# A change to a kernel

A Trainium2 kernel in raw Bass. Each change is traced through the code before it is run; then its result is given, and at the end why.

## The inputs

From the reference program:

~~~python
kernel_name = 'mk_xattn_ffn_d4_seqx_r8_7de162'
~~~

The reference program's inputs, by name, type and shape:

~~~text
x: float32 [16, 64, 256]
ctx_2048: float32 [16, 64, 256]
L0_xattn_w: float32 [256]
L0_xattn_u: float32 [256]
L0_ffn_W_gate: float32 [16, 256]
L0_ffn_W_qkv: float32 [768, 256]
L1_xattn_wq: float32 [256, 256]
L1_xattn_bq: float32 [256]
L1_xattn_wkv: float32 [512, 256]
L1_xattn_bkv: float32 [512]
L1_xattn_wp: float32 [256, 256]
L1_xattn_bp: float32 [256]
L1_ffn_input2: float32 [256, 256]
L1_ffn_scale: float32 []
L1_ffn_scale1: float32 []
L2_ffn_w_gate_up: float32 [2048, 256]
L2_ffn_w_proj: float32 [256, 1024]
L3_ffn_gate_w: float32 [8, 256]
L3_ffn_w1: float32 [8, 896, 256]
L3_ffn_w2: float32 [8, 256, 896]
L3_ffn_w3: float32 [8, 896, 256]
~~~

## The kernel

This version passes the check below. Parts that the changes do not touch are left out, as marked.

~~~python
from contextlib import ExitStack
import concourse.bass as bass
from concourse import mybir
F32 = mybir.dt.float32
BF16 = mybir.dt.bfloat16
I32 = mybir.dt.int32
U32 = mybir.dt.uint32
ALU = mybir.AluOpType
ACT = mybir.ActivationFunctionType
AX = mybir.AxisListType
P = 128
B, T, D = 16, 64, 256
N = B * T
NT = N // P
# ... lines 15 to 22 left out
UNITS = N // DH
# ... lines 24 to 34 left out
SLOTS = (2 * N + E8 * (P - 1)) // P
ROWS8 = 2 * N + SLOTS * P
STAGES = 8
# ... lines 38 to 40 left out
    def link(self, ins):
        self.n = self.n + 1
        ins.then_inc(self.sem, 1)
        self.eng.wait_ge(self.sem, self.n)
def program(nc, x, ctx_2048, ctx_channels, L0_xattn_w, L0_xattn_u, L0_ffn_W_gate, L0_ffn_W_qkv, L1_xattn_wq, L1_xattn_bq,
            L1_xattn_wkv, L1_xattn_bkv, L1_xattn_wp, L1_xattn_bp, L1_ffn_input2, L1_ffn_scale, L1_ffn_scale1,
            L2_ffn_w_gate_up, L2_ffn_w_proj, L3_ffn_gate_w, L3_ffn_experts, out):
    with ExitStack() as ctx:
# ... lines 49 to 58 left out
        X = sb("X", [P, NT * D])
        XN = sb("XN", [P, NT * D])
# ... lines 61 to 90 left out
        def ps(b, lo=0, hi=512):
            return bank[b // 2][:, 512 * (b % 2) + lo:512 * (b % 2) + hi]
        C = carve(NT * D)
        CT = carve(KC, N)
        XT = carve(KC, N)
# ... lines 96 to 114 left out
        x_done = sem("residual_tiles_done")
        s_out = sem("out_stored")
        s_turn, s_turned = sem("turned_in_psum"), sem("turned_ready")
        TURN = {n: 2 * KC * j for j, n in enumerate(("wkv", "att0", "att1", "att1out", "tern", "moe"))}
# ... lines 119 to 124 left out
        DEC, O, G, A, E, A2, E2, EV2, PS_, QS_, EV, DEN, NUM = ([carve(N + 4) for _ in range(KC)] for _ in range(13))
        wqs = carve(4, 4)
        top[0] = after_raw
        QT = carve(KC, N)
# ... lines 129 to 132 left out
        KT = wide[:, 0:KC * N].rearrange("p (a b) -> p a b", a=KC)
        V = wide[:, KC * N:KC * N + NT * D].rearrange("p (a b) -> p a b", a=NT)
        wide_at = [KC * N + NT * D]
# ... lines 136 to 160 left out
        cpart = [carve(N * D // P, dt=BF16, at=N * D // P // 2 * j) for j in range(3)]
        crest = carve(N * D // P // 2, at=N * D // P // 2 * 3)
        qpart = [carve(N * D // P, dt=BF16) for j in range(3)]
        qrest = [carve(D) for _ in range(2)]
        PT5 = [carve(N) for j in range(4)]
        f8a, f8b = carve(N), carve(N)
        q1T = carve(KC, N, dt=BF16)
# ... lines 168 to 172 left out
        q1 = wide[:, 2 * N:3 * N].bitcast(BF16)
# ... lines 174 to 176 left out
        OALL = [wide[:, N * (2 + j):N * (3 + j)].rearrange("p (q d) -> p q d", d=D) for j in range(2)]
        NUM5 = [wide[:, at + D * j:at + D * j + D] for at in (4 * N, 0) for j in range(2)]
        DEN5 = [wide[:, at + 2 * D + D * j:at + 3 * D + D * j] for at in (4 * N, 0) for j in range(2)]
# ... lines 180 to 206 left out
        XT6 = carve(KC, N)
        x6rest = carve(KC, N)
        x6 = [carve(KC, N, dt=BF16) for _ in range(3)]
# ... lines 210 to 222 left out
        XT8 = wide[:, 0:KC * N].rearrange("p (c t) -> p c t", c=KC)
        at8 = [KC * N]
# ... lines 225 to 235 left out
        cnt_b = small(NT * E8 // 2).bitcast(BF16)
        before = small(P // 2).bitcast(BF16)
        onesb = small(P // 2).bitcast(BF16)
# ... lines 239 to 245 left out
        weight8 = sb("weight8", [P, 2, NT])
# ... lines 247 to 253 left out
        YG = region[:, 0:2 * NT * D].rearrange("p (k t d) -> p k t d", k=2, t=NT)
# ... lines 255 to 265 left out
        xn_dram = nc.dram_tensor("norm_rows", (N, D), F32, kind="Internal").ap()
        ys_dram = nc.dram_tensor("choice_results", (ROWS8, D), F32, kind="Internal").ap()
        s_moe = Signals("moe_")
        def tile_stats(e, s, i):
            e.wait_ge(x_done, NT * (s - 1) + i + 1)
            e.bn_stats(stats[:, 6 * i:6 * i + 6], X[:, D * i:D * i + D])
        def vec_norm(e, ch, s, first=0):
            if s and s != 5:
                e.wait_ge(x_done, NT * s)
            for i in range(first, NT):
                if s == 5:
                    e.wait_ge(x_done, NT * (s - 1) + i + 1)
                last = e.bn_stats(stats[:, 6 * i:6 * i + 6], X[:, D * i:D * i + D])
# ... lines 279 to 284 left out
        def norm_tiles(e, s, lo, hi):
            e.wait_ge(s_rstd, NT * s + hi)
            for i in range(lo, hi):
                e.tensor_scalar(XN[:, D * i:D * i + D], X[:, D * i:D * i + D], meanvar[:, 2 * i:2 * i + 1],
                                rstd[:, i:i + 1], ALU.subtract, ALU.mult).then_inc(s_xn, 1)
        def norm_variance(e, ch, s, lo, hi, first=None):
            for i in range(lo if first is None else first, hi):
                last = e.bn_stats(stats[:, 6 * i:6 * i + 6], X[:, D * i:D * i + D])
# ... lines 293 to 300 left out
        def quantise(e, ch, src, dst, sc):
            ch.link(e.tensor_reduce(sc[:, 0:1], src, AX.X, ALU.max, apply_absolute_value=True))
# ... lines 303 to 333 left out
        def pool_attention(e, ch, s):
# ... lines 335 to 354 left out
            else:
# ... lines 356 to 369 left out
                for i in range(NT):
                    xi = X[:, D * i:D * i + D]
                    e.tensor_tensor(xi, xi, bprow, ALU.add).then_inc(s_att["bias_added"], 1)
        def pe_attention(e, s, token_to_channel, turn_half, project_half):
# ... lines 374 to 388 left out
            def key_value(i):
# ... lines 390 to 394 left out
                if i == 0:
                    e.wait_ge(s_turned, TURN["att0"] + KC)
                    e.wait_ge(x_done, NT)
# ... lines 398 to 501 left out
        def act_attention(e, ch, s, leave, turned, leave_half):
# ... lines 503 to 514 left out
            def key_T(i):
# ... lines 516 to 518 left out
                e.activation(kTs, ps(4 + i % 2, 320, 320 + P), ACT.Copy).then_inc(s_att["key_T_ready"], 1)
            def probs(i):
# ... lines 521 to 523 left out
                e.activation(PR[i % 2], SS[i % 2], ACT.Exp, scale=HD ** -0.5).then_inc(s_att["probs_ready"], 1)
            def value_blocks(i):
# ... lines 526 to 535 left out
                for b in range(2):
                    for h2 in range(2):
# ... lines 538 to 543 left out
                        last = e.activation(dst, src, ACT.Copy)
                last.then_inc(s_att["value_blocks"], 1)
            def probs_T(i):
# ... lines 547 to 549 left out
                e.activation(PT[:, 0:512], bank[1][:, 0:512], ACT.Copy).then_inc(s_att["probs_T_scalar"], 1)
# ... lines 551 to 580 left out
        def vec_attention(e, ch, s):
            def quantise_norm(lo, hi):
                norm_tiles(e, 2, lo, hi)
                e.wait_ge(s_xn, 2 * NT + hi)
                amax, scale, inv = (gate[:, j, lo:hi] for j in range(3))
                half = XN[:, D * lo:D * hi]
                ch.link(e.tensor_reduce(amax, half.rearrange("p (t d) -> p t d", d=D), AX.X, ALU.max,
                                        apply_absolute_value=True))
                ch.link(e.tensor_scalar(scale, amax, 1.0 / 127.0, 1e-8, ALU.mult, ALU.max))
                ch.link(e.reciprocal(inv, scale))
                for i in range(lo, hi):
                    xi = XN[:, D * i:D * i + D]
                    last = e.tensor_scalar(xi, xi, inv[:, i - lo:i - lo + 1], 127.0, ALU.mult, ALU.min)
                ch.link(last)
                ch.link(e.tensor_scalar(half, half, -127.0, MAGIC, ALU.max, ALU.add))
                for i in range(lo, hi):
                    xi = XN[:, D * i:D * i + D]
                    e.tensor_scalar(xi, xi, MAGIC, scale[:, i - lo:i - lo + 1], ALU.subtract, ALU.mult)\
                        .then_inc(s_att["norm_quantised"], 1)
            def select(i):
# ... lines 601 to 608 left out
                e.tensor_reduce(nmx[:, 0:1], lg, AX.X, ALU.max, negate=True).then_inc(s_att["gates_read"], 1)
# ... lines 610 to 612 left out
                ch.link(e.tensor_reduce(gate[:, 5, 1:2], gate[:, 1, :], AX.X, ALU.max))
# ... lines 614 to 622 left out
                ch.link(e.tensor_reduce(SEL[:, i, :].rearrange("p (s d) -> p s d", d=HD),
                                        tmp.rearrange("p (s h d) -> p s d h", h=H, d=HD), AX.X, ALU.add))
                e.tensor_scalar(SEL[:, i, HD:2 * HD], SEL[:, i, HD:2 * HD], gate[:, 5, 2:3], None, ALU.mult).then_inc(s_att["kv_selected"], 1)
            def shift(i):
# ... lines 627 to 630 left out
                ch.link(e.tensor_reduce(gate[:, 6, :], src, AX.X, ALU.max))
# ... lines 632 to 640 left out
            def normalise(i):
# ... lines 642 to 645 left out
                if s == 0:
# ... lines 647 to 650 left out
                    xi = X[:, D * i:D * i + D]
                    e.tensor_tensor(xi, xi, dst, ALU.add).then_inc(x_done, 1)
# ... lines 653 to 658 left out
            for t in range(NT + 5):
# ... lines 660 to 671 left out
                if s == 0 and t == NT:
                    e.wait_ge(x_done, NT + 4)
# ... lines 674 to 676 left out
                if s == 0 and t == NT + 3:
                    e.wait_ge(x_done, 2 * NT)
# ... lines 679 to 681 left out
        def vec_middle(e, ch):
# ... lines 683 to 685 left out
            def variance(s, lo, hi):
                e.wait_ge(x_done, NT * (s - 1) + hi)
                norm_variance(e, ch, s, lo, hi, first=hi - 1)
            def add_attention(lo, hi):
                e.wait_ge(s_att["bias_added"], NT)
                for i in range(lo, hi):
                    e.wait_ge(s_att["projected"], i + 2 - i % 2)
                    xi = X[:, D * i:D * i + D]
                    e.tensor_tensor(xi, xi, ps(i // 2, D * (i % 2), D * (i % 2) + D), ALU.add).then_inc(x_done, 1)
                    stats_behind(3, i, lo)
                variance(3, lo, hi)
            def add_f8(lo, hi):
                for i in range(lo, hi):
                    e.wait_ge(s_f8["projected"], i + 2 - i % 2)
                    xi = X[:, D * i:D * i + D]
                    e.scalar_tensor_tensor(xi, ps(i // 2, D * (i % 2), D * (i % 2) + D), fsc[:, 4:5], xi,
                                           ALU.mult, ALU.add).then_inc(x_done, 1)
                    stats_behind(4, i, lo)
                variance(4, lo, hi)
            def round_half(hf):
                cols = slice(N * hf, N * hf + N)
# ... lines 707 to 729 left out
        def pe_f8(e):
            for hf in range(2):
# ... lines 732 to 740 left out
                e.wait_ge(x_done, 2 * NT + 4 * hf + 4)
# ... lines 742 to 746 left out
        def act_f8(e):
            def turned_f8(hf):
                for c in range(KC):
                    g = KC * hf + c
                    e.wait_ge(s_f8["turned_in_psum"], g + 1)
                    e.activation(q1T[:, c, 512 * hf:512 * hf + 512], ps(4 + g).bitcast(BF16)[:, 0:512], ACT.Copy).then_inc(s_f8["turned_ready"], 1)
# ... lines 753 to 757 left out
            e.activation(VT1[:, :, :, DH:2 * DH], ident[:, 0:1].broadcast_to([P, KC * (UNITS + 1) * DH]).rearrange(
                "p (c u k) -> p c u k", c=KC, k=DH), ACT.Copy, bias=1.0, scale=0.0)
            e.activation(VT1[:, :, UNITS, 0:DH], ident[:, 0:KC * DH].rearrange("p (c k) -> p c k", c=KC), ACT.Copy,
                         bias=1.0, scale=0.0).then_inc(s_chan["value_columns"], 1)
            e.wait_ge(s_loaded["ctxT"], 16)
            e.activation(VT1[:, :, 0:UNITS, 0:DH], CT.rearrange("p c (u k) -> p c u k", k=DH), ACT.Copy)\
# ... lines 764 to 833 left out
        def values_in(e, i):
            e.wait_ge(s_chan[f"values_stored{i % 2}"], 16 * (i // 2 + 1))
            if i >= SETS:
                e.wait_ge(x_done, 4 * NT + i - SETS + 1)
# ... lines 838 to 841 left out
        def pool_context_part(e, ch, h_, step):
            half = N * D // P // 2
# ... lines 844 to 862 left out
        def act_blanks(e, stacks, signal):
            for s in stacks:
                rows = s[64:P, :, :].rearrange("p u d -> p (u d)").bitcast(F32)
                last = e.activation(rows, ident[64:P, 0:1].broadcast_to([P - 64, STACK]), ACT.Copy, scale=0.0)
# ... lines 867 to 875 left out
        def score_bank(what, n):
            return ps(SCORE_BANKS[TURNS.index((what, n)) % len(SCORE_BANKS)])
        def turned_maxima(i):
            return score_bank("maxima", i)[0:TU * KC, 0:P]
        def bank_free(e, what, n):
            turn = TURNS.index((what, n)) - len(SCORE_BANKS)
# ... lines 882 to 889 left out
        def pe_channel(e):
            e.wait_ge(x_done, 3 * NT + 4)
# ... lines 892 to 910 left out
            def scores_T(w):
                i = w // TP5
                if w == 0:
                    e.wait_ge(x_done, 4 * NT)
# ... lines 915 to 941 left out
        def act_channel(e):
            def probs(w):
# ... lines 944 to 946 left out
                e.activation(PT5[w % 4], bank[1 + w % 2][:, :], ACT.Exp, scale=QSCALE).then_inc(s_chan["probs_ready"], 1)
            def values(w):
# ... lines 949 to 954 left out
                e.activation(OALL[i % 2][:, q % 4, :], ps(6, 0, D), ACT.Copy).then_inc(s_chan["values_copied"], 1)
# ... lines 956 to 971 left out
        def add_values(e, ch, i):
            e.wait_ge(s_chan["sums_inverted"], i + 1)
            ch.link(e.tensor_tensor(NUM5[i % SETS], NUM5[i % SETS], DEN5[i % SETS], ALU.mult))
            if i == NT - 1:
                e.wait_ge(x_done, 4 * NT + i)
            xi = X[:, D * i:D * i + D]
            e.tensor_tensor(xi, xi, NUM5[i % SETS], ALU.add).then_inc(x_done, 1)
        def vec_channel(e, ch):
            SIGNS = {9 * c + 3: c for c in range(TW // TCH)}
            def maxima(w):
                i = w // TP5
                for u in range(2):
# ... lines 984 to 988 left out
                    e.tensor_reduce(nmax[i % 2][:, at_:at_ + KC], score_bank("scores", n).rearrange("p (c n) -> p c n", c=KC),
                                    AX.X, ALU.max, negate=True).then_inc(s_chan["maxima_ready"], 1)
# ... lines 991 to 1026 left out
        def act_ternary_cast(e, c):
            e.wait_ge(s_tern[f"weights_loaded{c // 2}"], 32)
            e.activation(tern[:, ternary_slices(c)[0]], traw[c], ACT.Copy).then_inc(s_tern["weights_cast"], 1)
        def vec_ternary_sums(e, ch, c):
            cols, g = ternary_slices(c)
            e.wait_ge(s_tern["weights_cast"], c + 1)
            last = e.tensor_reduce(tscale[:, g], by_group(tern[:, cols]), AX.X, ALU.add, apply_absolute_value=True)
# ... lines 1034 to 1062 left out
        def vec_ternary(e, ch):
# ... lines 1064 to 1087 left out
            def add(i):
                e.wait_ge(s_tern["projected"], i + 1)
                e.wait_ge(s_tern["rms_inverted"], i + 1)
                xi = X[:, D * i:D * i + D]
                e.scalar_tensor_tensor(xi, ps(6 + i % 2, 0, D), sinv[:, i:i + 1], xi, ALU.mult, ALU.add).then_inc(x_done, 1)
                if i % 4:
                    tile_stats(e, 6, i - 1)
            def next_norm(t):
                if t == 5:
                    e.wait_ge(x_done, 5 * NT + 4)
# ... lines 1098 to 1123 left out
        def act_ternary(e, ch, turned):
            for g, (dst, _) in enumerate(t6_blocks()):
                e.wait_ge(s_tern["weights_turned"], g + 1)
                e.activation(dst, ps(g % 4 + 4).bitcast(BF16), ACT.Copy).then_inc(s_tern["weights_T_ready"], 1)
# ... lines 1128 to 1139 left out
            def hidden_T(i):
# ... lines 1141 to 1143 left out
                e.activation(HT6[i % 2][:, 0:512], bank[2][:, 0:512], ACT.Copy).then_inc(s_tern["hidden_T_scalar"], 1)
            tile_steps([(gate_silu, 0), (square, 0), (hidden_T, 1)])
        def pe_ternary(e, token_to_channel):
            e.wait_ge(s_chan["probs_ready"], PAIRS)
            e.wait_ge(s_chan["values_copied"], 4 * NT)
            for g, (_, blocks) in enumerate(t6_blocks()):
# ... lines 1150 to 1152 left out
                for j, b in enumerate(blocks):
# ... lines 1154 to 1179 left out
            def project(i):
                e.wait_ge(s_tern["hidden_T_scalar"], i + 1)
                e.wait_ge(s_tern["hidden_T_vector"], i + 1)
                if i >= 2:
                    e.wait_ge(x_done, 5 * NT + i - 1)
# ... lines 1185 to 1189 left out
        def pe_batch(e, turn_half):
# ... lines 1191 to 1201 left out
            def values(i):
                e.wait_ge(s_batch["values_weighed"], i + 1)
                if i >= 2:
                    e.wait_ge(x_done, 6 * NT + i - 1)
# ... lines 1206 to 1215 left out
        def act_batch(e):
            for i in range(NT):
# ... lines 1218 to 1221 left out
                for j in range(4):
                    last = e.activation(PR7[i % 2][:, j, :], bank[i % 2][:, D * j:D * j + D], ACT.Exp,
                                        bias=nmax7[:, i % 2, j:j + 1], scale=D ** -0.5, accum_out=sum7[:, i % 2, j:j + 1])
                last.then_inc(s_batch["probs_ready"], 1)
        def vec_batch(e, ch):
            e.wait_ge(x_done, 6 * NT)
            norm_variance(e, ch, 6, 4, NT, first=NT - 1)
            def maxima(i):
                e.wait_ge(s_batch["scores_made"], i + 1)
                if i >= 2:
                    e.wait_ge(s_batch["probs_ready"], i - 1)
                ch.link(e.tensor_reduce(nmax7[:, i % 2, :], bank[i % 2][:, :].rearrange("p (j d) -> p j d", d=D), AX.X,
                                        ALU.max, negate=True))
                e.tensor_scalar(nmax7[:, i % 2, :], nmax7[:, i % 2, :], D ** -0.5, None, ALU.mult).then_inc(s_batch["maxima_ready"], 1)
            def weigh(i):
                e.wait_ge(s_batch["probs_ready"], i + 1)
                if i >= 2:
                    e.wait_ge(s_batch["values_made"], i - 1)
                ch.link(e.reciprocal(sum7[:, i % 2, :], sum7[:, i % 2, :]))
                for b in range(2):
                    for ec in range(KC):
                        j = 2 * b + ec
                        last = e.tensor_scalar(VT7[i % 2][:, j, :], CT[:, ec, P * i + T * b:P * i + T * b + T],
                                               sum7[:, i % 2, j:j + 1], None, ALU.mult)
                last.then_inc(s_batch["values_weighed"], 1)
            def add(i):
                e.wait_ge(s_batch["values_made"], i + 1)
                xi = X[:, D * i:D * i + D]
                e.tensor_tensor(xi, xi, ps(4 + i % 2, 0, D), ALU.add).then_inc(x_done, 1)
                if i % 4:
                    tile_stats(e, 7, i - 1)
            for t in range(NT + 2):
                if t < NT:
                    maxima(t)
                if t == 0:
                    norm_tiles(e, 6, 4, NT)
                if 0 <= t - 1 < NT:
                    weigh(t - 1)
                if t == 6:
                    norm_tiles(e, 7, 0, 4)
                if 0 <= t - 2 < NT:
                    add(t - 2)
                if t == 5:
                    e.wait_ge(x_done, 6 * NT + 4)
                    norm_variance(e, ch, 7, 0, 4, first=3)
            e.wait_ge(x_done, 7 * NT)
            norm_variance(e, ch, 7, 4, NT, first=NT - 1)
            norm_tiles(e, 7, 4, NT)
        def sp_experts(e):
            e.wait_ge(x_done, 6 * NT)
            e.dma_start(gwT, L3_ffn_gate_w).then_inc(s_moe["router_loaded"], 16)
            for x8 in range(E8):
# ... lines 1274 to 1286 stand in the diff
            last = first + (SLOTS - first) // 2 * 2
            def step(w, par, check):
                for fn, lag in fns:
                    if not check or 0 <= w - lag < SLOTS:
                        fn(w - lag, (par - lag) % 2)
            for w in range(first):
                step(w, w % 2, True)
            with e.Fori(first, last, 2) as w:
                step(w, 0, False)
                step(w + 1, 1, False)
            for w in range(last, SLOTS + most):
                step(w, w % 2, True)
        def pool_experts(e, ch):
            pool_norm(e, 6, 4, NT)
            ch.link(e.memset(before_f, 1.0))
            ch.link(e.affine_select(out=before_f, in_=before_f, compare_op=ALU.is_ge, fill=0.0, base=-1,
                                    pattern=[[1, P]], channel_multiplier=-1))
            ch.link(e.tensor_copy(before, before_f))
            ch.link(e.memset(onesb, 1.0))
            ch.link(e.memset(reset, 1.0))
            ch.link(e.memset(reset[:, :, 0:1], 0.0))
            ch.link(e.memset(rc["ones"], 1.0))
            ch.link(e.iota(rev8, [[-1, E8]], base=E8, channel_multiplier=0, allow_small_or_imprecise_dtypes=True))
            ch.link(e.iota(tile_no, [[1, SLOTS]], base=0, channel_multiplier=0, allow_small_or_imprecise_dtypes=True))
            ch.link(e.iota(lane_no, [[1, P]], base=0, channel_multiplier=0, allow_small_or_imprecise_dtypes=True))
            ch.link(e.iota(slot_no, [[1, SLOTS]], base=0, channel_multiplier=0, allow_small_or_imprecise_dtypes=True))
            ch.link(e.iota(tile_base, [[P, 2 * NT]], base=0, channel_multiplier=0, allow_small_or_imprecise_dtypes=True))
            ch.link(e.iota(lane_1, [[0, 1]], base=1, channel_multiplier=1, allow_small_or_imprecise_dtypes=True))
            ch.link(e.iota(spare_row, [[P, SLOTS]], base=2 * N + 1, channel_multiplier=1, allow_small_or_imprecise_dtypes=True))
            e.sem_inc(s_moe["constants"], 1)
            pool_norm(e, 7, 0, 4)
            pool_norm(e, 7, 4, NT)
            e.wait_ge(s_moe["rows_known"], 1)
            e.wait_ge(s_moe["norm_stored"], 16)
            def load(s):
                if s >= 2:
                    e.wait_ge(s_moe["rows_turned"], s - 1)
                e.indirect_dma_start(xb[s % 2], None, xn_dram,
                                     bass.IndirectOffsetOnAxis(ap=from_row[:, s:s + 1], axis=0)).then_inc(s_moe[f"rows_in{s % 2}"], 16)
            def store(s):
                e.wait_ge(s_moe["results_ready"], s + 1)
                e.indirect_dma_start(ys_dram, bass.IndirectOffsetOnAxis(ap=to_row[:, s:s + 1], axis=0),
                                     yb[s % 2], None).then_inc(s_moe[f"results_stored{s % 2}"], 16)
            for w in range(SLOTS + 4):
                if w < SLOTS:
# ... lines 1332 to 1337 stand in the diff
            def per_tile(a):
# ... lines 1339 to 1345 stand in the diff
            e.tensor_tensor(r["lg"], lg, per_tile(v["mx"]), ALU.subtract).then_inc(s_moe["logits_shifted"], 1)
            e.wait_ge(s_moe["logits_exp"], 1)
            ch.link(e.tensor_reduce(v["z"], r["ex"], AX.X, ALU.add))
            ch.link(e.reciprocal(v["rz"], v["z"]))
            ch.link(e.tensor_tensor(r["pr"], r["ex"], per_tile(v["rz"]), ALU.mult))
            for src, m, o in (("pr", "m1", "o1"), ("p2", "m2", "o2")):
                ch.link(e.tensor_reduce(v[m], r[src], AX.X, ALU.max))
                ch.link(e.tensor_tensor(r["m"], r[src], per_tile(v[m]), ALU.is_equal))
                ch.link(e.tensor_tensor(r["key"], r["m"], per_expert(rev8), ALU.mult))
                ch.link(e.tensor_reduce(v["k"], r["key"], AX.X, ALU.max))
                ch.link(e.tensor_tensor(r[o], r["key"], per_tile(v["k"]), ALU.is_equal))
                if o == "o1":
                    ch.link(e.scalar_tensor_tensor(r["p2"], r["o1"], -2.0, r["pr"], ALU.mult, ALU.add))
            e.tensor_tensor(cnt_b.rearrange("p (t e) -> p t e", e=E8), r["o1"], r["o2"], ALU.add).then_inc(s_moe["choices_made"], 1)
            ch.link(e.tensor_tensor(v["den"], v["m1"], v["m2"], ALU.add))
# ... lines 1361 to 1367 stand in the diff
            ch.link(e.tensor_tensor(r["cnt"], r["inc"], r["tot"], ALU.subtract))
            ch.link(e.tensor_scalar(v["nt"], r["inc"][:, :, NT - 1], 1.0 / P, (P - 1) / (2.0 * P), ALU.mult, ALU.add))
            ch.link(e.tensor_scalar(v["nt"], v["nt"], MAGIC, None, ALU.add))
            ch.link(e.tensor_scalar(v["nt"], v["nt"], MAGIC, None, ALU.subtract))
            ch.link(e.tensor_tensor_scan(v["end"], v["ones"], v["nt"], 0.0, ALU.mult, ALU.add))
            ch.link(e.tensor_tensor(v["base"], v["end"], v["nt"], ALU.subtract))
            ch.link(e.tensor_scalar(v["base"], v["base"], float(P), None, ALU.mult))
            ch.link(e.tensor_tensor(r["pos"], ps(6, 0, 64).rearrange("p (t e) -> p t e", e=E8),
                                    r["cnt"].rearrange("p e t -> p t e"), ALU.add))
            ch.link(e.tensor_tensor(r["pos"], r["pos"], per_expert(v["base"]), ALU.add))
            for k, o in enumerate(("o1", "o2")):
                ch.link(e.tensor_tensor(r["sel"], r["pos"], r[o], ALU.mult))
                ch.link(e.tensor_reduce(posk[:, k, :], r["sel"], AX.X, ALU.add))
            ch.link(e.tensor_scalar(slot_of, posk, 1.0 / P, -(P - 1) / (2.0 * P), ALU.mult, ALU.add))
            ch.link(e.tensor_scalar(slot_of, slot_of, MAGIC, None, ALU.add))
            ch.link(e.tensor_scalar(slot_of, slot_of, MAGIC, None, ALU.subtract))
            ch.link(e.scalar_tensor_tensor(lane_of, slot_of, -float(P), posk, ALU.mult, ALU.add))
            ch.link(e.tensor_tensor(hi_hot[:, :, 0, :], slot_no.unsqueeze(1).broadcast_to([P, 2 * NT, SLOTS]),
                                    slot_of.rearrange("p k t -> p (k t)").unsqueeze(2).broadcast_to([P, 2 * NT, SLOTS]), ALU.is_equal))
            ch.link(e.tensor_tensor(hi_hot[:, :, 1, :], hi_hot[:, :, 0, :],
                                    tile_base.unsqueeze(2).broadcast_to([P, 2 * NT, SLOTS]), ALU.mult))
            ch.link(e.tensor_scalar(hi_hot[:, :, 0, :], hi_hot[:, :, 0, :], lane_1, None, ALU.mult))
# ... lines 1390 to 1396 stand in the diff
            ch.link(e.tensor_tensor(source, source, spare, ALU.add))
            ch.link(e.tensor_copy(to_row[:, :], source))
            e.tensor_scalar(from_row[:, :], to_row[:, :], N - 1, None, ALU.bitwise_and).then_inc(s_moe["rows_known"], 1)
            ch.link(e.tensor_tensor(cmp8, tile_no.unsqueeze(2).broadcast_to([P, SLOTS, E8]),
                                    v["end"].unsqueeze(1).broadcast_to([P, SLOTS, E8]), ALU.is_ge))
            ch.link(e.tensor_reduce(etf, cmp8, AX.X, ALU.add))
            ch.link(e.tensor_scalar(etf, etf, E8 - 1.0, float(ESIZE), ALU.min, ALU.mult))
            e.tensor_copy(etab[:, :], etf).then_inc(s_moe["tile_experts"], 1)
            def hidden(s, par):
                if later(s, 2):
                    e.wait_ge(s_moe["hidden_turned"], s - 1)
                for hf in range(2):
                    cols = slice(I8 // 2 * hf, I8 // 2 * (hf + 1))
                    e.wait_ge(s_moe["silu_ready"], 2 * s + hf + 1)
                    e.tensor_tensor(HB8[par][:, cols], silu8[:, cols], bank[hf][:, 512:512 + I8 // 2], ALU.mult)\
                        .then_inc(s_moe["hidden_ready"], 1)
            def hidden_T(s, par):
                e.wait_ge(s_moe["hidden_turned"], s + 1)
                if later(s, 2):
                    e.wait_ge(s_moe["down_made"], s - 1)
                e.tensor_copy(HT8[par][:, 512:I8], bank[2][:, 512:I8]).then_inc(s_moe["hidden_T_vector"], 1)
            def result(s, par):
                e.wait_ge(s_moe["down_made"], s + 1)
                if later(s, 2):
# ... lines 1421 to 1427 stand in the diff
                e.scalar_tensor_tensor(xi, YG[:, 1, i, :], weight8[:, 1, i:i + 1], xi, ALU.mult, ALU.add).then_inc(x_done, 1)
        def act_experts(e, leave_half):
            leave_half(XT8, 0, 6, s_turn, s_turned, base=TURN["moe"])
            leave_half(XT8, 1, 0, s_turn, s_turned, base=TURN["moe"])
            e.wait_ge(s_moe["logits_shifted"], 1)
            e.activation(route["ex"], route["lg"], ACT.Exp).then_inc(s_moe["logits_exp"], 1)
            e.wait_ge(s_xn, 8 * NT)
            e.dma_start(xn_dram.rearrange("(t p) d -> p t d", p=P), XN[:, :].rearrange("p (t d) -> p t d", d=D))\
                .then_inc(s_moe["norm_stored"], 16)
            e.wait_ge(s_moe["tile_experts"], 1)
            e.wait_ge(s_moe["rows_known"], 1)
            def rows_T(s, par):
                e.wait_ge(s_moe["rows_turned"], s + 1)
                if later(s, 2):
                    e.wait_ge(s_moe["gate_up_made"], 2 * s - 2)
                e.activation(xbT[par], ps(6, 0, D), ACT.Copy).then_inc(s_moe["rows_T_ready"], 1)
            def gate_silu(s, par):
                for hf in range(2):
                    e.wait_ge(s_moe["gate_up_made"], 2 * s + hf + 1)
                    if later(s, 1):
                        e.wait_ge(s_moe["hidden_ready"], 2 * s + hf - 1)
                    e.activation(silu8[:, I8 // 2 * hf:I8 // 2 * (hf + 1)], bank[hf][:, 0:I8 // 2], ACT.Silu)\
                        .then_inc(s_moe["silu_ready"], 1)
            def hidden_T(s, par):
                e.wait_ge(s_moe["hidden_turned"], s + 1)
                if later(s, 2):
# ... lines 1454 to 1461 stand in the diff
                if hf == 1:
                    e.wait_ge(s_xn, 8 * NT)
                    turn_half(XN, 1, 0)
                e.wait_ge(s_turned, TURN["moe"] + KC * (hf + 1))
                for i in range(4 * hf, 4 * hf + 4):
# ... lines 1467 to 1481 stand in the diff
                e.wait_ge(s_moe[f"rows_in{par}"], 8 * (s - par) + 16)
                if later(s, 1):
                    e.wait_ge(s_moe["rows_T_ready"], s)
                for c in range(KC):
                    last = e.transpose(ps(6, P * c, P * c + P), xb[par][:, P * c:P * c + P], ident[:, :])
                last.then_inc(s_moe["rows_turned"], 1)
            def expert(s):
                return e.value_load(etab[0:1, bass.ds(s, 1)], min_val=0, max_val=(E8 - 1) * ESIZE)
            def gate_up(s, par):
                off = expert(s)
                e.wait_ge(s_moe["rows_T_ready"], s + 1)
                hw = I8 // 2
                for hf in range(2):
                    if later(s, 1):
                        e.wait_ge(s_moe["hidden_ready"], 2 * s + hf - 1)
                    for c in range(KC):
                        for gu in range(2):
                            last = e.matmul(bank[hf][:, 512 * gu:512 * gu + hw], xbT[par][:, P * c:P * c + P],
                                            region[:, bass.ds(off + (2 * gu + c) * I8 + hw * hf, hw)],
                                            start=(c == 0), stop=(c == KC - 1))
                    last.then_inc(s_moe["gate_up_made"], 1)
            def hidden_T(s, par):
                e.wait_ge(s_moe["hidden_ready"], 2 * s + 2)
                if later(s, 1):
                    e.wait_ge(s_moe["hidden_T_scalar"], s)
                    e.wait_ge(s_moe["hidden_T_vector"], s)
                for k in range(I8 // P):
                    last = e.transpose(bank[2][:, P * k:P * k + P], HB8[par][:, P * k:P * k + P], ident[:, :])
                last.then_inc(s_moe["hidden_turned"], 1)
            def down(s, par):
                off = expert(s)
                e.wait_ge(s_moe["hidden_T_scalar"], s + 1)
                e.wait_ge(s_moe["hidden_T_vector"], s + 1)
                if later(s, 1):
                    e.wait_ge(s_moe["results_ready"], s)
                for k in range(I8 // P):
                    last = e.matmul(ps(7, 0, D), HT8[par][:, P * k:P * k + P],
                                    region[:, bass.ds(off + 4 * I8 + D * k, D)], start=(k == 0), stop=(k == I8 // P - 1))
                last.then_inc(s_moe["down_made"], 1)
            slot_steps(e, [(rows_T, 0), (down, 3), (hidden_T, 2), (gate_up, 1)])
        block = ctx.enter_context(nc.Block())
        def tiles_in(e, hf, dst, src, what):
            e.dma_start(dst[:, 4 * D * hf:4 * D * hf + 4 * D].rearrange("p (t d) -> p t d", d=D),
                        src[8 * hf:8 * hf + 8].rearrange("(t b) s d -> (b s) t d", b=2)).then_inc(s_loaded[what], 16)
        def wkv_cols(c, hf, lead=0):
            return slice(512 * hf + lead, 512 * hf + 512 + lead)
        UNITS_WKV = [(c, hf) for hf in range(2) for c in range(KC)]
        @block.sync
        def _(e):
            for hf in range(2):
                tiles_in(e, hf, X[:, :], x, f"x{hf}")
            e.dma_start(wq_raw, L1_xattn_wq.rearrange("(r p) d -> p r d", p=P)).then_inc(s_loaded["wqp"], 16)
            e.dma_start(wp_raw, L1_xattn_wp.rearrange("(r p) d -> p r d", p=P)).then_inc(s_loaded["wqp"], 16)
            e.dma_start(CT, ctx_channels).then_inc(s_loaded["ctxT"], 16)
            for dst, src in ((bqcol, L1_xattn_bq), (bkcol, L1_xattn_bkv[0:D])):
                e.dma_start(dst, src.rearrange("(c p) -> p c", p=P), allow_slow_non_contiguous=True).then_inc(s_loaded["wkv"], 16)
            for dst, src in ((bvrow, L1_xattn_bkv[D:2 * D]), (bprow, L1_xattn_bp)):
                e.dma_start(dst, src.partition_broadcast(P)).then_inc(s_loaded["wkv"], 16)
            e.dma_start(C.rearrange("p (t d) -> p t d", d=D),
                        ctx_2048.rearrange("(t b) s d -> (b s) t d", b=2)).then_inc(s_loaded["ctx"], 16)
            e.dma_start(wqkvT, L0_ffn_W_qkv).then_inc(s_loaded["wqkv"], 16)
            e.dma_start(wgT, L0_ffn_W_gate).then_inc(s_loaded["wqkv"], 16)
            e.dma_start(wkvT, L1_xattn_wkv).then_inc(s_loaded["wkv"], 16)
            e.wait_ge(x_done, NT)
            e.dma_start(q2_raw, L1_ffn_input2.rearrange("(c p) d -> p c d", p=P)).then_inc(s_f8["weights_loaded"], 16)
            e.dma_start(fsc[:, 0:1], L1_ffn_scale.unsqueeze(0).partition_broadcast(P)).then_inc(s_f8["weights_loaded"], 16)
            e.dma_start(fsc[:, 1:2], L1_ffn_scale1.unsqueeze(0).partition_broadcast(P)).then_inc(s_f8["weights_loaded"], 16)
            for c in range(TW // TCH):
                sp_ternary_load(e, c)
            for i in range(NT):
                sp_context_parts(e, i)
# ... lines 1553 to 1563 stand in the diff
        def _(e):
            ch = Chain(e, s_pool)
            e.memset(half_neg[:, :], -0.5)
            ch.link(e.memset(ident[:, :], 0.0))
            ch.link(e.affine_select(out=ident[:, :], in_=ident[:, :], compare_op=ALU.not_equal, fill=1.0, base=0,
                                    pattern=[[-1, P]], channel_multiplier=1))
            e.tensor_copy(identb[:, :], ident[:, :]).then_inc(s_ident, 1)
            ch.link(e.memset(headmask, 1.0))
            ch.link(e.affine_select(out=headmask, in_=headmask, compare_op=ALU.is_ge, fill=0.0, base=0,
                                    pattern=[[-HD, HC]], channel_multiplier=1))
            ch.link(e.affine_select(out=headmask, in_=headmask, compare_op=ALU.is_ge, fill=0.0, base=HD - 1,
                                    pattern=[[HD, HC]], channel_multiplier=-1))
            ch.link(e.iota(revh, [[-1, H]], base=H, channel_multiplier=0, allow_small_or_imprecise_dtypes=True))
            ch.link(e.memset(causal_f, 0.0))
            for b in range(2):
                ch.link(e.affine_select(out=causal_f[T * b:T * b + T, :], in_=causal_f[T * b:T * b + T, :],
                                        compare_op=ALU.is_ge, fill=MASKED, base=0, pattern=[[-1, T]],
                                        channel_multiplier=1))
            ch.link(e.tensor_copy(causal, causal_f.unsqueeze(1).broadcast_to([P, HC, T])))
            for v in VBD:
                ch.link(e.memset(v, 0.0))
            for v in VBD:
                for h2 in range(2):
                    e.memset(v[T * h2:T * h2 + T, :, :, (HD + 1) * h2 + HD:(HD + 1) * h2 + HD + 1], 1.0)\
                        .then_inc(s_att["consts"], 1)
            e.wait_ge(s_att["consts"], 4)
            for hf in range(2):
                pool_norm(e, 0, 4 * hf, 4 * hf + 4)
            e.wait_ge(s_loaded["ctxT"], 16)
            for u, (c, hf) in enumerate(UNITS_WKV):
                cols = wkv_cols(c, hf)
                if u:
                    e.wait_ge(s_den, u)
                e.wait_ge(s_e2, u + 1)
                e.tensor_tensor(EV2[c][:, cols], E2[c][:, cols], CT[:, c, cols], ALU.mult).then_inc(s_ev2, 1)
                e.wait_ge(s_e1, u + 1)
                e.tensor_tensor(EV[c][:, cols], E[c][:, cols], CT[:, c, cols], ALU.mult).then_inc(s_ev, 1)
                if u == 2:
                    pool_norm(e, 1, 0, 4)
            pool_norm(e, 1, 4, NT)
            pool_attention(e, ch, 0)
            pool_attention(e, ch, 1)
            for s in (3, 4):
# ... lines 1607 to 1612 left out
        def _(e):
# ... lines 1614 to 1645 left out
            for g, (_, srcs) in enumerate(blocks):
# ... lines 1647 to 1655 left out
            for u, (c, hf) in enumerate(UNITS_WKV):
# ... lines 1657 to 1671 left out
        def _(e):
# ... lines 1673 to 1682 left out
            def leave_half(dst, hf, first, full, done, bias=None, base=0):
                for c in range(KC):
                    e.wait_ge(full, base + KC * hf + c + 1)
                    d = dst[:, c, 512 * hf:512 * hf + 512]
                    if bias is None:
                        e.activation(d, ps(first + c), ACT.Copy).then_inc(done, 1)
                    else:
                        e.activation(d, ps(first + c), ACT.Identity, bias=bias[:, c:c + 1]).then_inc(done, 1)
            for c in range(KC):
                ch.link(e.activation(DEC[c][:, 0:N], ident[:, 0:1].broadcast_to([P, N]), ACT.Identity, bias=wcol[:, c:c + 1], scale=0.0))
                e.activation(DEC[c][:, 0:N:T], ident[:, 0:N // T], ACT.Copy, bias=NEG, scale=0.0).then_inc(s_dec, 1)
            turned(XT, 4, "wkv")
            for u, (c, hf) in enumerate(UNITS_WKV):
# ... lines 1696 to 1698 left out
                for (p, sp, bp), (q, sq, bq_), done in (((A2[c], 1.0, nwcol), (E2[c], -1.0, wcol), s_e2),
                                                        ((A[c], 1.0, ucol), (E[c], -1.0, nucol), s_e1)):
                    e.activation(p[:, cols], g, ACT.Relu, bias=bp[:, c:c + 1], scale=sp)
                    ch.link(e.activation(q[:, cols], g, ACT.Relu, bias=bq_[:, c:c + 1], scale=sq))
                    e.activation(p[:, cols], p[:, cols], ACT.Exp, scale=-1.0)
                    e.activation(q[:, cols], q[:, cols], ACT.Exp, scale=-1.0).then_inc(done, 1)
            leave(KT, 0, s_att["k_in_psum"], s_att["k_ready"], bkcol)
            for j in range(NT // 2):
                e.wait_ge(s_att["v_in_psum"], 2 * j + 2)
                e.activation(V[:, 2 * j:2 * j + 2, :].rearrange("p t d -> p (t d)"), ps(j), ACT.Copy)\
                    .then_inc(s_att["v_copied"], 2)
            for g, (dst, srcs) in enumerate(w_blocks()):
                e.wait_ge(s_wps, g + 1)
                n = dst.shape[1]
                e.activation(dst, ps(g % 4, 0, n), ACT.Copy).then_inc(s_wt, 1)
# ... lines 1714 to 1721 left out
        def _(e):
# ... lines 1723 to 1742 left out
            for u, (c, hf) in enumerate(UNITS_WKV):
# ... lines 1744 to 1749 left out
            Xv = X[:, :].rearrange("p (t d) -> p t d", d=D)
            def out_tiles(u):
# ... lines 1752 to 1754 left out
                e.tensor_tensor(xs, xs, ps(4 + u).rearrange("p (t d) -> p t d", d=P), ALU.add).then_inc(x_done, 2)
            for u, (c, hf) in enumerate(UNITS_WKV):
# ... lines 1757 to 1772 left out
                if u == 2:
                    out_tiles(0)
                    out_tiles(1)
                    e.wait_ge(x_done, 4)
# ... lines 1777 to 1780 left out
            e.wait_ge(x_done, NT)
# ... lines 1782 to 1797 left out
def kernel(**inputs):
# ... lines 1799 to 1806 left out
    inputs["ctx_channels"] = _channel_rows(_np.asarray(inputs["ctx_2048"]).reshape(N, D))
# ... lines 1808 to 1818 left out
~~~

## The check

Each version is built for the chip and then run in the instruction-level simulator with its race detector on. The run must end, and the outputs must be finite and agree with the reference within bounds. A version can fail by a data race, a semaphore race, a deadlock, NaN or inf, wrong values, a read of memory that it has not written, or a refusal by the build. The simulator fills memory that was never written with NaN and refuses most reads of bytes that still belong to an earlier tile.

## Change 1, to the kernel above

~~~diff
--- before.py
+++ after.py
@@ -1274,13 +1274,14 @@
                 if x8 == E8 - 2:
                     e.wait_ge(x_done, 7 * NT)
                 e.dma_start(region[:, ESIZE * x8:ESIZE * x8 + ESIZE], L3_ffn_experts[x8]).then_inc(s_moe["experts_loaded"], 16)
-        def results_in(e, j):
+        ASIDE8 = (1, 3, 5)
+        BY_VECTOR = [i for i in range(NT) if i not in ASIDE8]
+        LEAVE8 = (0, 2, 1, 4, 6, 3, 7, 5)
+        def results_in(e, i):
             e.wait_ge(s_moe["results_stored0"], 16 * ((SLOTS + 1) // 2))
             e.wait_ge(s_moe["results_stored1"], 16 * (SLOTS // 2))
-            for k in range(2):
-                e.dma_start(YG[:, k, 2 * j:2 * j + 2, :],
-                            ys_dram[N * k + 2 * P * j:N * k + 2 * P * (j + 1), :].rearrange("(t p) d -> p t d", p=P))\
-                    .then_inc(s_moe[f"results_in{j}"], 16)
+            e.dma_start(YG[:, :, i, :], ys_dram[0:2 * N, :].rearrange("(k t p) d -> t p k d", k=2, p=P)[i])\
+                .then_inc(s_moe[f"results_in{i // 2}"], 16)
         def slot_steps(e, fns):
             most = 4
             first = most + 2 + most % 2
@@ -1332,6 +1333,14 @@
                     load(w)
                 if w >= 4:
                     store(w - 4)
+            for n, i in enumerate(ASIDE8):
+                xi = X[:, D * i:D * i + D]
+                for k in range(2):
+                    e.wait_ge(s_moe["results_weighed"], 2 * n + k + 1)
+                    if k == 0:
+                        ch.link(e.tensor_tensor(xi, xi, YG[:, 0, i, :], ALU.add))
+                    else:
+                        e.tensor_tensor(xi, xi, YG[:, 1, i, :], ALU.add).then_inc(s_moe["added_gpsimd"], 1)
         def vec_experts(e, ch):
             r, v = route, rc
             wide_e = [P, NT, E8]
@@ -1339,7 +1348,7 @@
                 return a.unsqueeze(2).broadcast_to(wide_e)
             def per_expert(a):
                 return a.unsqueeze(1).broadcast_to(wide_e)
-            e.wait_ge(s_moe["logits_in_psum"], 1)
+            e.wait_ge(s_moe["routing_made"], 1)
             e.wait_ge(s_moe["constants"], 1)
             lg = ps(7, 0, NT * E8).rearrange("p (t e) -> p t e", e=E8)
             ch.link(e.tensor_reduce(v["mx"], lg, AX.X, ALU.max))
@@ -1361,7 +1370,7 @@
             ch.link(e.reciprocal(v["den"], v["den"]))
             e.tensor_tensor(weight8[:, 0, :], v["m1"], v["den"], ALU.mult)
             ch.link(e.tensor_tensor(weight8[:, 1, :], v["m2"], v["den"], ALU.mult))
-            e.wait_ge(s_moe["ranks_made"], 1)
+            e.wait_ge(s_moe["routing_made"], 2)
             ch.link(e.tensor_copy(r["tot"], ps(6, 64, 128).rearrange("p (t e) -> p e t", e=E8)))
             ch.link(e.tensor_tensor_scan(r["inc"].rearrange("p a b -> p (a b)"), reset.rearrange("p a b -> p (a b)"),
                                          r["tot"].rearrange("p a b -> p (a b)"), 0.0, ALU.mult, ALU.add))
@@ -1390,7 +1399,7 @@
             for k in range(2):
                 e.tensor_tensor(lo_hot[:, NT * k:NT * k + NT, :], lane_no.unsqueeze(1).broadcast_to([P, NT, P]),
                                 lane_of[:, k, :].unsqueeze(2).broadcast_to([P, NT, P]), ALU.is_equal).then_inc(s_moe["rows_marked"], 1)
-            e.wait_ge(s_moe["rows_summed"], 1)
+            e.wait_ge(s_moe["routing_made"], 3)
             ch.link(e.tensor_copy(spare, ps(3, SLOTS, 2 * SLOTS)))
             ch.link(e.scalar_tensor_tensor(source, ps(3, 0, SLOTS), -1.0, spare, ALU.add, ALU.add))
             ch.link(e.scalar_tensor_tensor(spare, source, 0.0, spare_row, ALU.is_lt, ALU.mult))
@@ -1421,7 +1430,7 @@
                     e.wait_ge(s_moe[f"results_stored{par}"], 8 * (s - par))
                 e.tensor_copy(yb[par], ps(7, 0, D)).then_inc(s_moe["results_ready"], 1)
             slot_steps(e, [(hidden_T, 2), (result, 3), (hidden, 1)])
-            for i in range(NT):
+            for i in BY_VECTOR:
                 e.wait_ge(s_moe[f"results_in{i // 2}"], 32)
                 xi = X[:, D * i:D * i + D]
                 ch.link(e.scalar_tensor_tensor(xi, YG[:, 0, i, :], weight8[:, 0, i:i + 1], xi, ALU.mult, ALU.add))
@@ -1454,8 +1463,13 @@
                     e.wait_ge(s_moe["down_made"], s - 1)
                 e.activation(HT8[par][:, 0:512], bank[2][:, 0:512], ACT.Copy).then_inc(s_moe["hidden_T_scalar"], 1)
             slot_steps(e, [(rows_T, 0), (hidden_T, 2), (gate_silu, 1)])
-            for j in (1, 3):
-                results_in(e, j)
+            for i in range(1, NT, 2):
+                results_in(e, i)
+            for i in ASIDE8:
+                e.wait_ge(s_moe[f"results_in{i // 2}"], 32)
+                for k in range(2):
+                    e.activation(YG[:, k, i, :], YG[:, k, i, :], ACT.Copy, scale=weight8[:, k, i:i + 1])\
+                        .then_inc(s_moe["results_weighed"], 1)
         def pe_experts(e, turn_half):
             e.wait_ge(s_moe["router_loaded"], 16)
             for hf in range(2):
@@ -1467,15 +1481,15 @@
                     for c in range(KC):
                         last = e.matmul(ps(7, E8 * i, E8 * i + E8), XT8[:, c, P * i:P * i + P], gwT[:, c, :], start=(c == 0),
                                         stop=(c == KC - 1))
-            last.then_inc(s_moe["logits_in_psum"], 1)
+            last.then_inc(s_moe["routing_made"], 1)
             e.wait_ge(s_moe["choices_made"], 1)
             e.matmul(ps(6, 0, 64), before, cnt_b, start=True, stop=True)
-            e.matmul(ps(6, 64, 128), onesb, cnt_b, start=True, stop=True).then_inc(s_moe["ranks_made"], 1)
+            e.matmul(ps(6, 64, 128), onesb, cnt_b, start=True, stop=True).then_inc(s_moe["routing_made"], 1)
             for j in range(2 * NT):
                 e.wait_ge(s_moe["rows_marked"], 1 + j // NT)
                 last = e.matmul(ps(3, 0, 2 * SLOTS), lo_hot[:, j, :], hi_hot[:, j, :, :].rearrange("p v s -> p (v s)"),
                                 start=(j == 0), stop=(j == 2 * NT - 1))
-            last.then_inc(s_moe["rows_summed"], 1)
+            last.then_inc(s_moe["routing_made"], 1)
             e.wait_ge(s_moe["tile_experts"], 1)
             e.wait_ge(s_moe["experts_loaded"], 16 * E8)
             def rows_T(s, par):
@@ -1553,11 +1567,14 @@
             sp_first_keys(e)
             sp_channel(e)
             sp_experts(e)
-            for j in (0, 2):
-                results_in(e, j)
+            for i in range(0, NT, 2):
+                results_in(e, i)
             out_tiles = out.rearrange("(t b) s d -> t (b s) d", b=2)
-            for i in range(NT):
-                e.wait_ge(x_done, NT * (STAGES - 1) + i + 1)
+            for i in LEAVE8:
+                if i in ASIDE8:
+                    e.wait_ge(s_moe["added_gpsimd"], ASIDE8.index(i) + 1)
+                else:
+                    e.wait_ge(x_done, NT * (STAGES - 1) + BY_VECTOR.index(i) + 1)
                 e.dma_start(out_tiles[i], X[:, D * i:D * i + D]).then_inc(s_out, 16)
             e.wait_ge(s_out, 16 * NT)
         @block.gpsimd
~~~

### Trace

1. Hunks in order.
- ASIDE8, BY_VECTOR and LEAVE8 are added. `results_in` takes a tile and issues one DMA into `YG[:, :, i, :]`, incrementing `results_in{i // 2}`.
- GpSimd gains a tail of six adds into X tiles 1, 3 and 5, with `results_weighed` and `added_gpsimd`.
- Three vector waits become `routing_made` 1, 2 and 3.
- The final vector loop runs over BY_VECTOR.
- The scalar tail issues four loads, then six in-place scalings of YG by `weight8`.
- TensorE's three increments all go to `routing_made`.
- Sync issues the even loads and stores the tiles in LEAVE8 order.

2. Slots and stored counts. With E8 = 8, `SLOTS = (2 * N + E8 * (P - 1)) // P` is (2048 + 1016) // 128 = 23. GpSimd stores s = 0..22 (w = 4..26), 12 even and 11 odd. The waits are 16*12 = 192 and 16*11 = 176, which are the full totals, so no partial DMA completion can meet them.

3. Address of the new load. `ys_dram[0:2 * N, :]` under "(k t p) d -> t p k d" with k=2, p=128 gives t = 8. Index i leaves [128, 2, 256], with source row 1024k + 128i + p. For i = 5, k = 1 that is 1664 + p. The old form gave N + 256*2 + 128*1 + p = 1664 + p, the same row. The destination `YG[:, :, i, :]` is [128, 2, 256] with dim 0 on partitions and a k step of 2048 elements inside the row. The last index, k=1, i=7, ends at 4096, the end of YG. The shapes match and the innermost runs are contiguous.

4. Does YG overwrite expert weights that TensorE still reads? YG aliases `region`. A load is issued only after every result store. Store 22 waits `results_ready` 23, and result 22 waits `down_made` 23. TensorE's last read of `region` is that down matmul, since its gate_up came before it in program order. Both issuing queues carry the two waits, so the aliasing is ordered.

5. `results_in{j}` now has increments from two queues: tile 2j on sync and tile 2j+1 on scalar, 16 each. Could a wait be met by a mixture? Every wait asks for 32, the whole total, so both transfers have landed. The Trainium skill's DMA page warns about waits that a later DMA's early increments can fill; here there is no later DMA on the semaphore. Vector tile 0 waits for tile 1's load too, which costs time only.

6. `routing_made`. TensorE increments it on the last logits matmul (1), then waits `choices_made`, which vector signals only after its wait for 1. The `onesb` matmul makes it 2. The next increment follows the `rows_marked` waits for up to 2, which vector signals after its wait for 2. The last matmul makes it 3. Each wait therefore has exactly one possible count state, and banks 7, 6 and 3 are read behind the same matmuls as before. No printed line uses the removed names any more. Three names go and three arrive, so the semaphore count does not grow if Signals makes them by name; its lines are left out.

7. Scalar tail. It first issues loads 1, 3, 5, 7, then waits `results_in0`, `results_in1` and `results_in2` for 32. Tiles 0, 2 and 4 come from sync before sync's store loop, so there is no cycle. The operands are `YG[:, k, i, :]` [128, 256] F32 in SBUF and a [128, 1] F32 scale. The scalar engine page allows a per-partition pointer scale in SBUF, and the function is Copy with an immediate bias, as elsewhere.

8. Who orders `weight8` before this read? Vector writes `weight8[:, 0, :]` without a link, then `weight8[:, 1, :]` with `ch.link`. The vector queue is strict FIFO per the Trainium skill's PSUM page, and the link waits for the later op. Vector then increments `rows_known` and `tile_experts` far later, and scalar has waited both before its slot steps. Nothing printed rewrites `weight8`. That read is ordered.

9. Counts of `results_weighed`: tile 1 gives 1, 2; tile 3 gives 3, 4; tile 5 gives 5, 6. GpSimd waits 2n + k + 1: n=0 → 1, 2; n=1 → 3, 4; n=2 → 5, 6. The only incrementer is the scalar engine, in order, so each value names one activation. The scaled slices are disjoint, and apart from GpSimd, which reads them in its adds, no other compute engine touches YG for tiles 1, 3 and 5: vector's tiles are [0, 2, 4, 6, 7].

10. GpSimd adds into X. All operands are in SBUF, F32, [128, 256], legal there. The first add is linked, so the second reads a completed xi. Is the older X value ordered? Vector's stage-7 loop wrote X and vector waited `x_done` for 7*NT, then ran `norm_tiles` for stage 7, and only later signalled `rows_known`, which GpSimd waited before its first load. Vector's reads of X in `norm_tiles` finish before that too. GpSimd's own earlier `pool_norm` bodies are left out, but they precede a long chain that runs through `s_xn` and the stored norm rows. The tail follows all 23 stores in program order, so the stores cannot be blocked by it.

11. Does the chain counter stay valid? `Chain.link` increments its own n and waits for exactly that value. The extra three links continue the sequence on `s_pool`, whose printed use is that chain only. Indirect DMAs use other semaphores.

12. Output. Vector increments `x_done` from 56: tile 0 → 57, 2 → 58, 4 → 59, 6 → 60, 7 → 61. Sync in LEAVE8 order: 0 waits 57; 2 waits 58; 1 waits added 1; 4 waits 59; 6 waits 60; 3 waits added 2; 7 waits 61; 5 waits added 3. Each of the eight tiles appears once, so `s_out` reaches 128, which is `16 * NT`. A wait for `x_done` 64 would hang, but none is printed; vector's closing lines are left out.

13. Values: x + w0*y0 + w1*y1 is kept for tiles 1, 3 and 5, with the products rounded separately in F32. Any difference is tiny.

14. Weighing. No fault is found in the printed lines. The riskiest new access is scalar's in-place scaling of YG followed by GpSimd's read, closed by `e.wait_ge(s_moe["results_weighed"], 2 * n + k + 1)` behind the full 32 on `results_in`. The forecast is that the version passes, with small doubt left for the unseen builder check of a pointer scale on Copy and for the left-out lines.

Verdict before the run: it passes the check (chance of passing: 90 in 100).

### Result

The version passed the check. It also gave the right result on a Trainium2 chip.

## Why change 1 passed

A near version failed with a semaphore race:

~~~text
SemaphoreRace: DVE (I-7920) waits for semaphore $162 moe_results_in0 >= 16, which can be met by SP (I-299) (incremented it to 16) and also by SP (I-308) (incremented it to 64): on hardware the wait may pass after either.
~~~

From that version to this one (the hunks that bear on the fault; 5 others are left out):

~~~diff
--- before.py
+++ after.py
@@ -1282,5 +1282,5 @@
             e.wait_ge(s_moe["results_stored1"], 16 * (SLOTS // 2))
             e.dma_start(YG[:, :, i, :], ys_dram[0:2 * N, :].rearrange("(k t p) d -> t p k d", k=2, p=P)[i])\
-                .then_inc(s_moe[f"results_in{i % 2}"], 16)
+                .then_inc(s_moe[f"results_in{i // 2}"], 16)
         def slot_steps(e, fns):
             most = 4
@@ -1432,9 +1432,8 @@
             slot_steps(e, [(hidden_T, 2), (result, 3), (hidden, 1)])
             for i in BY_VECTOR:
-                e.wait_ge(s_moe[f"results_in{i % 2}"], 16 * (i // 2 + 1))
+                e.wait_ge(s_moe[f"results_in{i // 2}"], 32)
                 xi = X[:, D * i:D * i + D]
                 ch.link(e.scalar_tensor_tensor(xi, YG[:, 0, i, :], weight8[:, 0, i:i + 1], xi, ALU.mult, ALU.add))
-                e.scalar_tensor_tensor(xi, YG[:, 1, i, :], weight8[:, 1, i:i + 1], xi, ALU.mult, ALU.add)\
-                    .then_inc(s_moe["added_vector"], 1)
+                e.scalar_tensor_tensor(xi, YG[:, 1, i, :], weight8[:, 1, i:i + 1], xi, ALU.mult, ALU.add).then_inc(x_done, 1)
         def act_experts(e, leave_half):
             leave_half(XT8, 0, 6, s_turn, s_turned, base=TURN["moe"])
@@ -1468,5 +1467,5 @@
                 results_in(e, i)
             for i in ASIDE8:
-                e.wait_ge(s_moe["results_in1"], 16 * (i // 2 + 1))
+                e.wait_ge(s_moe[f"results_in{i // 2}"], 32)
                 for k in range(2):
                     e.activation(YG[:, k, i, :], YG[:, k, i, :], ACT.Copy, scale=weight8[:, k, i:i + 1])\
~~~

The easiest place to break was the count on the new per-tile loads. Each tile is now one DMA, and `.then_inc(s_moe[f"results_in{i // 2}"], 16)` gives each semaphore exactly two: tile 2j from sync and tile 2j+1 from scalar. Both consumers, the BY_VECTOR loop and the scalar tail, wait for 32. That is the full total, so the wait means both transfers have landed, in whichever order they finish.

The near version keyed the semaphore by `i % 2`. Sync's four loads (tiles 0, 2, 4, 6) then took `results_in0` to 64, while vector waited for `16 * (i // 2 + 1)`, which is 16 for tile 0. The message names that pair: the DVE wait for 16 can be met by SP (I-299), which reached 16, and by SP (I-308), which reached 64. The Trainium skill's DMA page gives the rule: DMAs in flight may finish out of order, and two sharing one semaphore can fill a partial count before the first has fully landed. Scalar's waits on `results_in1` had the same form.

The new GpSimd adds are held by `results_weighed`, which one engine raises in order. `weight8` is ordered by its link and by scalar's waits on `tile_experts` and `rows_known`.

The trace in hindsight. The forecast was right. Step 5 decided it: it recounted two DMAs of 16 per `results_in` semaphore and a wait for all 32. Steps 2, 6 and 12 recount correctly: 192 and 176, `routing_made` 1 to 3, and `x_done` 57 to 61.

Step 9 holds too: beside scalar, which scales `YG` for tiles 1, 3 and 5, and GpSimd, which reads it, no compute engine touches those slices. The `results_weighed` waits order GpSimd's reads, as the step's own counts show.

Steps 6, 10 and 12 touched left-out lines: the Signals class, the `pool_norm` body and vector's closing lines. The result settles the doubts about the pointer scale on Copy and about a late wait for `x_done`.

To carry over. When a change splits loads into more DMAs, count for each semaphore all the DMAs that can be in flight together and check that every wait asks for their full total; a partial count such as 16 of 64 does not name one transfer.
